# A change to a kernel

A Trainium2 kernel in raw Bass. Each change is traced through the code before it is run; then its result is given, and at the end why.

## The inputs

From the reference program:

~~~python
kernel_name = 'mk_adaln_d1_jaxref_r4_f8030c'
_drawn_inputs = setup_inputs
def setup_inputs(seed: int=0):
    np.random.seed(seed)
    _w = jnp.asarray
    def _L0_attn_setup():
        import jax, jax.numpy as jnp
        import numpy as np
        BATCH, SEQ, D_MODEL, D_STATE = (4, 1024, 512, 256)
        key = jax.random.key(seed)
        kx, kb, kc = jax.random.split(key, 3)
        x = jax.random.normal(kx, (BATCH, SEQ, D_MODEL), dtype=jnp.float32)
        B = jax.random.normal(kb, (D_STATE, D_MODEL), dtype=jnp.float32) * 0.01
        C = jax.random.normal(kc, (D_MODEL, D_STATE), dtype=jnp.float32) * 0.01
        D = jnp.zeros((D_MODEL,), dtype=jnp.float32)
        return {'x': x, 'B': B, 'C': C, 'D': D}
    _L0_attn_in = _L0_attn_setup()
    def _L0_ffn_setup():
        import jax, jax.numpy as jnp
        import numpy as np
        E = 8
        K = 2
        DIM = 512
        INTER = 352
        N_SHARED = 2
        STD = 0.02
        key = jax.random.key(seed)
        ks = jax.random.split(key, 9)
        B, S = (2, 512)
        return {'x': jax.random.normal(ks[0], (B, S, DIM), dtype=jnp.float32), 'gate_w': jax.random.normal(ks[1], (E, DIM), dtype=jnp.float32) * STD, 'router_bias': jnp.zeros((E,), dtype=jnp.float32), 'W1': jax.random.normal(ks[2], (E, DIM, INTER), dtype=jnp.float32) * STD, 'W3': jax.random.normal(ks[3], (E, DIM, INTER), dtype=jnp.float32) * STD, 'W2': jax.random.normal(ks[4], (E, INTER, DIM), dtype=jnp.float32) * STD, 'sw1': jax.random.normal(ks[5], (N_SHARED * INTER, DIM), dtype=jnp.float32) * STD, 'sw3': jax.random.normal(ks[6], (N_SHARED * INTER, DIM), dtype=jnp.float32) * STD, 'sw2': jax.random.normal(ks[7], (DIM, N_SHARED * INTER), dtype=jnp.float32) * STD}
    _L0_ffn_in = _L0_ffn_setup()
    _L0_c = _w((lambda *s: np.random.randn(*s).astype(np.float32) * 0.05)(1, 512))
    _L0_wmod = _w((lambda *s: np.random.randn(*s).astype(np.float32) * 0.05)(512, 6 * 512) * 512 ** (-0.5))
    _d = {'L0_attn_x': _L0_attn_in['x'], 'L0_attn_B': _L0_attn_in['B'], 'L0_attn_C': _L0_attn_in['C'], 'L0_attn_D': _L0_attn_in['D'], 'L0_ffn_gate_w': _L0_ffn_in['gate_w'], 'L0_ffn_router_bias': _L0_ffn_in['router_bias'], 'L0_ffn_W1': _L0_ffn_in['W1'], 'L0_ffn_W3': _L0_ffn_in['W3'], 'L0_ffn_W2': _L0_ffn_in['W2'], 'L0_ffn_sw1': _L0_ffn_in['sw1'], 'L0_ffn_sw3': _L0_ffn_in['sw3'], 'L0_ffn_sw2': _L0_ffn_in['sw2'], 'L0_c': _L0_c, 'L0_wmod': _L0_wmod}
    _x0 = _d['L0_attn_x']
    _d['L0_attn_x'] = jax.random.normal(jax.random.fold_in(jax.random.key(seed), 1), (1, 2048, 512), dtype=_x0.dtype)
    del _x0
    return _d
def setup_inputs(seed=0):
    import zlib
    import numpy as np
    out = dict(_drawn_inputs(seed))
    spreads = {'L0_attn_D': (0.0, 0.325), 'L0_ffn_router_bias': (0.0, 0.8)}
    factors = {'L0_attn_B': 6.532,
     'L0_attn_C': 6.521,
     'L0_ffn_gate_w': 8.0,
     'L0_ffn_W1': 7.96,
     'L0_ffn_W3': 7.806,
     'L0_ffn_W2': 7.794,
     'L0_ffn_sw1': 3.999,
     'L0_ffn_sw3': 3.911,
     'L0_ffn_sw2': 3.904}
    for name, (base, spread) in spreads.items():
        noise = np.random.default_rng([zlib.crc32(name.encode()), seed]).standard_normal(out[name].shape)
        drawn = base * np.exp(spread * noise) if base else spread * noise
        out[name] = jnp.asarray(drawn.astype(out[name].dtype))
    for name, factor in factors.items():
        out[name] = (out[name] * factor).astype(out[name].dtype)
    return out
~~~

## The kernel

This version passes the check below. Parts that the changes do not touch are left out, as marked.

~~~python
from contextlib import ExitStack
import concourse.bass as bass
from concourse import mybir
F32 = mybir.dt.float32
F32R = mybir.dt.float32r
BF16 = mybir.dt.bfloat16
I32 = mybir.dt.int32
U32 = mybir.dt.uint32
ALU = mybir.AluOpType
ACT = mybir.ActivationFunctionType
AX = mybir.AxisListType
P = 128
T, D, N, F, E = 2048, 512, 256, 352, 8
KD, KN = D // P, N // P
NT = T // P
NP = NT // 2
KF = -(-F // P)
FP = KF * P
UP = 2 * F
WSZ = KD * UP + KF * D
WDN = KD * UP
PIECES = [(0, WDN // 2), (WDN // 2, WDN), (WDN, WSZ)]
NW = len(PIECES)
SMAX = 2 * T // P + E
# ... lines 25 to 31 stand in the diff
EPS = 1e-5
BIG = 3.0e38
_sizes = [("ident", P), ("tri", P), ("ones", P), ("io", 2 * E), ("io8", 2 * E), ("eoff", E),
          ("steps", SMAX), ("thr", NT), ("even", SMAX // 2), ("jseq", E + 2), ("jseq0", E + 2),
          ("par", E + 4)]
COL, _at = {}, 0
for _n, _s in _sizes:
    COL[_n] = (_at, _at + _s)
    _at += _s
CW = _at
TB_ROW, TB_OFF = 0, SMAX
TB_NEED = TB_OFF + SMAX + 1
TB_ORDER = TB_NEED + SMAX + 1
# ... lines 45 to 50 left out
def build(nc, x, ccol, wmod, bt, ct, dvec, gwt, rb, w_all, consts, out):
# ... lines 52 to 54 left out
    with ExitStack() as ctx:
        def sb(name, shape, dt=F32):
            return ctx.enter_context(nc.sbuf_tensor(name, shape, dt))
        def sem(name):
            return ctx.enter_context(nc.semaphore(name))
        bank = [ctx.enter_context(nc.psum_tensor(f"bank{i}", [P, 512], F32)) for i in range(8)]
        cst = sb("cst", [P, CW])
        def const(name):
            return cst[:, COL[name][0]:COL[name][1]]
        ident = const("ident")
        tri_b = sb("tri_b", [P, P], BF16)
        ones_b = sb("ones_b", [P, P], BF16)
        x_all = sb("x_all", [P, NT, D])
# ... lines 68 to 88 left out
        thi = sb("thi", [P, KD, 2 * P], F32R)
        tlo = sb("tlo", [P, KD, 2 * P], F32R)
        st = sb("st", [P, KN, 2 * P])
        shi = sb("shi", [P, KN, 2 * P], F32R)
        slo = sb("slo", [P, KN, 2 * P], F32R)
        xtf = sb("xtf", [P, 2, D])
        bn1 = sb("bn1", [P, 2, 6])
        bn2 = sb("bn2", [P, 2, 6])
        mv1 = sb("mv1", [P, 2, 2])
        mv2 = sb("mv2", [P, 2, 2])
        ve1 = sb("ve1", [P, 2])
        ve2 = sb("ve2", [P, 2])
        rs1 = sb("rs1", [P, 2])
# ... lines 102 to 113 stand in the diff
        sw = sb("sw", [P, 2, NT])
        den = sb("den", [P, NT])
        wts = sb("wts", [P, NT, 2])
        pos = sb("pos", [P, NT, 2])
        nE = sb("nE", [P, E])
        idx = [[sb(f"idx{j}{k}", [P, 1], U32) for k in range(2)] for j in range(2)]
        tr = sb("tr", [1, SMAX])
        ev = sb("ev", [1, SMAX // 2])
        ti = sb("ti", [1, TBW], I32)
        tl = sb("tl", [P, E])
        cum = sb("cum", [P, E])
        base = sb("base", [P, E])
        ne = sb("ne", [1, E])
# ... lines 127 to 141 left out
        btr = xtf[:, :, :].rearrange("p b d -> p (b d)").rearrange("p (k n) -> p k n", k=KD)
# ... lines 143 to 145 left out
        ring = [x_all[:, NT // 2 + r * KD:NT // 2 + (r + 1) * KD, :] for r in range(2)] + [
# ... lines 147 to 176 left out
        s_tanh = sem("s_tanh")
# ... lines 178 to 191 left out
        s_rt = sem("s_rt")
# ... lines 193 to 209 left out
        def iterations(eng, body, first=0):
            for it in range(first, 5):
                body(it, it, it)
            with eng.Fori(5, NP) as it:
                body(it, 5, NP - 1)
            for it in range(NP, NP + 4):
# ... lines 216 to 230 left out
        def pairs_of_b(eng):
            return eng.value_load(ti[0:1, TB_ITERS:TB_ITERS + 1], min_val=NP - 2, max_val=SMAX // 2 - 2) + 2
        def is_last(lo):
            return int(lo == NP + 2)
        def live(lag, lo, hi):
            return lo - lag >= 0 and hi - lag < NP
        def routes(lo, hi):
            return lo - 4 >= 0 and hi - 4 < NP - 1
# ... lines 239 to 243 left out
        def steps(eng, iters, step):
# ... lines 245 to 253 left out
            with eng.Fori(2, NP - 1) as c:
                for j in range(2):
                    step(iters + c, j, c, False)
            for j in range(2):
                step(iters + (NP - 1), j, NP - 1, j == 1)
        @block.sync
        def _(sp):
# ... lines 261 to 275 left out
            sp.dma_start(dbc, dvec.to_broadcast([P, D])).then_inc(l_attn, 16)
# ... lines 277 to 284 left out
            sp.dma_start(rbias[:, :], rb.to_broadcast([P, E])).then_inc(l_gate, 16)
            sp.wait_ge(pchain, 3)
            sp.dma_start(ys[SMIN * P:, :].rearrange("(s p) d -> p s d", p=P),
                         zrow[:, :].unsqueeze(1).to_broadcast([P, SMAX - SMIN, D])).then_inc(s_pad, 16)
# ... lines 289 to 292 left out
            def body(it, lo, hi):
# ... lines 294 to 301 left out
                if is_last(lo):
                    sp.wait_ge(s_nat, NP * 16)
                    sp.wait_ge(s_xd, NP)
                    sp.dma_start(hrow[1], hs[(NP - 1) * 2 * P:NP * 2 * P, :].rearrange("(b p) d -> p b d", p=P)
# ... lines 306 to 319 left out
            sp.wait_ge(s_scat, 64 * NP)
# ... lines 321 to 323 left out
            sp.wait_ge(s_h2T, NP)
# ... lines 325 to 360 left out
            with sp.Fori(1, NP - 2) as c:
# ... lines 362 to 364 left out
            next_c(iters + (NP - 2), 0, NT - 1)
            store_out(NP - 3, 1)
            for c in (NP - 2, NP - 1):
                for j in range(2):
                    store_out(c, j)
            for j in range(2):
                sp.wait_ge(q["C", "ydma"][j], 16 * NP)
        @block.gpsimd
        def _(pool):
# ... lines 374 to 394 left out
            def with_d(it, lo, hi):
                if live(1, lo, hi):
# ... lines 397 to 400 left out
                    for j in range(2):
                        pool.tensor_tensor(tmpa[:, j, :], tbuf[:, j, :], a12[:, 0, :], ALU.mult).then_inc(s_xa, 1)
                    pool.wait_ge(s_xa, p * 2 + 2)
                    for j in range(2):
                        pool.tensor_tensor(tmpa[:, j, :], tmpa[:, j, :], a12[:, 1, :], ALU.add).then_inc(s_xb, 1)
                    pool.wait_ge(s_xb, p * 2 + 2)
                    xp = x_all[:, bass.ds(p * 2, 2), :]
                    pool.tensor_tensor(xp, xp, tmpa[:, :, :], ALU.add).then_inc(s_xd, 1)
            def body(it, lo, hi):
                if lo > 1:
                    with_d(it, lo, hi)
                if live(2, lo, hi):
                    p = it - 2
                    pool.wait_ge(s_st2, p * 2 + 2)
                    pool.tensor_tensor(ve2[:, :], mv2[:, :, 1], eps_t[:, :], ALU.add).then_inc(s_ve2, 1)
# ... lines 416 to 419 left out
                if live(0, lo, hi):
                    pool.wait_ge(s_st1, it * 2 + 2)
                    pool.tensor_tensor(ve1[:, :], mv1[:, :, 1], eps_t[:, :], ALU.add).then_inc(s_ve1, 1)
# ... lines 423 to 431 left out
                def scatter(p, last):
                    landed, known = 16 if last else value(pool, p * 16 + 16), value(pool, p * KR + KR)
                    pool.wait_ge(s_fold, 1)
                    pool.wait_ge(s_hrow[last], landed)
                    pool.wait_ge(s_rt, known)
                    for j in range(2):
                        for k in range(2):
                            pool.indirect_dma_start(
                                xs[:, :], bass.IndirectOffsetOnAxis(ap=idx4[last][:, 2 * j + k:2 * j + k + 1], axis=0),
                                hrow[last][:, j, :], None).then_inc(s_scat, 16)
                if is_last(lo):
                    scatter(it - 4, 0)
                    scatter(it - 3, 1)
                if routes(lo, hi) and not is_last(lo):
                    scatter(it - 4, 0)
                if lo in (NP, NP + 1):
                    low(1, WSZ, [[0, 1], [2]][lo - NP])
# ... lines 449 to 451 left out
            for n in range(KN):
                pool.tensor_tensor(cga[:, n, :], cga[:, n, :], mods[:, 2, :], ALU.mult).then_inc(s_cga, 1)
            pool.tensor_tensor(a12[:, 0, :], dbc, mods[:, 2, :], ALU.mult).then_inc(s_a12, 1)
            pool.wait_ge(s_a12, 1)
            pool.tensor_tensor(a12[:, 1, :], a12[:, 0, :], mods[:, 0, :], ALU.mult).then_inc(s_a12, 1)
            pool.wait_ge(s_a12, 2)
            pool.tensor_tensor(a12[:, 0, :], a12[:, 0, :], mods[:, 1, :], ALU.mult).then_inc(s_a12, 1)
# ... lines 459 to 464 left out
            pool.tensor_tensor(down_a, down_a, mods[:, 5, :].unsqueeze(1).to_broadcast([P, KF, D]),
                               ALU.mult).then_inc(s_w2g, 1)
# ... lines 467 to 474 left out
            fetch(table(TB_ORDER + 1, 0, E), 0, lambda: pool.wait_ge(q["A", "dn"], NT))
# ... lines 476 to 488 left out
            def gather(i, j, first):
# ... lines 490 to 494 left out
                for k, dst in ((0, tbuf), (1, xtf)):
# ... lines 496 to 500 left out
            with pool.Fori(1, NP) as i:
# ... lines 502 to 504 left out
        def _(act):
            def hidden(p, j, lo):
# ... lines 507 to 511 left out
                if not is_last(lo):
# ... lines 513 to 524 left out
            def body(it, lo, hi):
# ... lines 526 to 533 left out
                                       ACT.Copy).then_inc(s_thi, 1)
                    if lo == 1:
                        first_weights(0)
                        first_weights(1)
                if live(3, lo, hi):
                    p = it - 3
                    act.wait_ge(s_h2T, p + 1)
                    if lo > 3:
                        act.wait_ge(q["A", "up"], p * 2)
                    for j in range(2):
                        act.activation(xah[:, j, :], bank[4 + j][:, :], ACT.Copy).then_inc(q["A", "xhi"], 1)
                        if is_last(lo):
                            act.activation(xtf[:, j, :], bank[4 + j][:, :], ACT.Copy).then_inc(s_xtf, 1)
# ... lines 547 to 553 stand in the diff
                    hidden(p, 0, lo)
                if live(1, lo, hi):
                    p = it - 1
                    act.wait_ge(s_stp, p + 1)
                    if lo > 1:
                        act.wait_ge(s_slo, p)
                    else:
                        act.wait_ge(s_fold, 1)
                        act.wait_ge(s_a12, 1)
                    for n in range(KN):
                        act.activation(st[:, n, :], bank[6][:, n * 2 * P:(n + 1) * 2 * P], ACT.Tanh,
                                       bias=bsa[:, n:n + 1]).then_inc(s_tanh, 1)
                    act.wait_ge(s_tanh, p * 2 + 2)
# ... lines 567 to 569 left out
                if is_last(lo):
                    pad(act, E - PAD_ACT, E, s_pad_act)
                if live(3, lo, hi):
                    hidden(it - 3, 1, lo)
                    if not is_last(lo):
                        p = it - 3
                        act.wait_ge(s_lg, p * 2 + 2)
                        act.activation(sc[:, bass.ds(p * 2, 2), :], lg[:, bass.ds(p * 2, 2), :],
# ... lines 578 to 580 left out
            def modulation(i):
                m = WM[i]
                act.wait_ge(s_mod, i + 1)
                act.activation(mods[:, m, :], bank[i % 2][:, :], ACT.Identity,
                               bias=const("ones")[:, 0:1] if m in (1, 4) else zrow[:, 0:1]).then_inc(s_modc, 1)
# ... lines 586 to 619 left out
            act.wait_ge(s_stp, NP)
# ... lines 621 to 625 left out
        def _(pe):
            def product(dst, pairs):
                n = len(pairs)
                for m, (ah, al, bh, bl) in enumerate(pairs):
                    pe.matmul(dst, ah, bh, start=(m == 0), stop=False)
                    pe.matmul(dst, ah, bl, start=False, stop=False)
                    mm = pe.matmul(dst, al, bh, start=False, stop=(m == n - 1))
                return mm
            def modulation(i):
# ... lines 635 to 637 left out
                for k in range(KD):
                    mm = pe.matmul(bank[i % 2][:, :], silb[k], ring[i % 4][:, k, :],
                                   start=(k == 0), stop=(k == KD - 1))
                mm.then_inc(s_mod, 1)
# ... lines 642 to 645 left out
            for j in range(2):
                for k in range(KD):
                    mm = pe.transpose(bank[4 + j][:, k * P:(k + 1) * P], mods[:, j, k * P:(k + 1) * P], ident)
            mm.then_inc(s_colT, 1)
# ... lines 650 to 652 left out
            for n in range(KN):
                for k in range(KD):
                    mm = pe.matmul(bank[6][:, n:n + 1], btr[:, k, n * P:(n + 1) * P],
                                   cols[:, 0, k:k + 1], start=(k == 0), stop=(k == KD - 1))
            mm.then_inc(s_bsaT, 1)
            def transposes(dst, src):
                for k in range(KD):
                    mm = pe.transpose(dst[:, k * P:(k + 1) * P], src[:, k * P:(k + 1) * P], ident)
                return mm
            def up(sec, i, j, off, there=None):
                xh, xl = (xah, xal) if sec == "A" else (xbh, xbl)
                pe.wait_ge(q[sec, "xlo"], i * 2 + (j + 1))
                for m in range(KD):
# ... lines 666 to 668 left out
                    for h in range(2):
# ... lines 670 to 677 left out
                        mm = pe.matmul(dst, xl[:, j, a], wh, start=False, stop=(m == KD - 1))
                mm.then_inc(q[sec, "up"], 1)
            def down(sec, i, j, off, to, there=None):
# ... lines 681 to 683 left out
                for m in range(KF):
# ... lines 685 to 687 left out
                    dst = bank[to + j][:, :]
                    pe.matmul(dst, gth[:, a], wh, start=(m == 0), stop=False)
                    pe.matmul(dst, gth[:, a], wl, start=False, stop=False)
                    mm = pe.matmul(dst, gtl[:, a], wh, start=False, stop=(m == KF - 1))
                mm.then_inc(q[sec, "dn"], 1)
            def turn_g(dst):
                for m in range(KF):
                    mm = pe.transpose(dst[:, m * P:(m + 1) * P], gbuf[:, m * P:(m + 1) * P], ident)
                return mm
            def body(it, lo, hi):
                if live(1, lo, hi):
# ... lines 699 to 705 left out
                    for j in range(2):
                        mm = transposes(bank[2 + j], tbuf[:, j, :])
                    mm.then_inc(s_tT, 1)
                if live(3, lo, hi):
# ... lines 710 to 713 left out
                    for j in range(2):
                        mm = transposes(bank[4 + j], h2[:, j, :])
                    mm.then_inc(s_h2T, 1)
                if live(2, lo, hi):
                    p = it - 2
                    pe.wait_ge(s_slo, p + 1)
                    if lo > 2:
                        pe.wait_ge(s_x1, p * 2)
                    if lo == 3:
                        pe.wait_ge(s_modc, 6)
                    if lo > 3:
                        pe.wait_ge(q["A", "y"], (it - 4) * 2 + 1)
                    for j in range(2):
                        t = slice(j * P, (j + 1) * P)
                        mm = product(bank[j][:, :], [(shi[:, n, t], slo[:, n, t], chi[:, n, :], clo[:, n, :])
                                                     for n in range(KN)])
                    mm.then_inc(s_at, 1)
                def last_tile():
# ... lines 732 to 755 stand in the diff
                        pe.wait_ge(s_gwl, 1)
                    if live(1, lo, hi):
                        pe.wait_ge(s_tlo, (it - 1) * 2 + 2)
                    if lo > 3:
                        pe.wait_ge(q["A", "g"], (it - 3) * 2)
                        pe.wait_ge(s_lg, (it - 3) * 2)
                    up("A", it - 3, 0, 0)
                if live(2, lo, hi):
                    pe.wait_ge(s_x1, (it - 2) * 2 + 2)
# ... lines 765 to 771 stand in the diff
                    else:
                        pe.wait_ge(q["A", "xhi"], (it - 3) * 2 + 2)
                    pe.wait_ge(q["A", "g"], (it - 3) * 2 + 1)
                    turn_g(bank[4]).then_inc(q["A", "gt"], 1)
                if live(1, lo, hi):
                    p = it - 1
                    pe.wait_ge(s_thi, p * 2 + 2)
                    pe.wait_ge(s_tlo, p * 2 + 2)
                    if lo > 1:
                        pe.wait_ge(s_tanh, p * 2)
                    for n in range(KN):
                        t = slice(n * P, (n + 1) * P)
                        mm = product(bank[6][:, n * 2 * P:(n + 1) * 2 * P],
                                     [(bhi[:, k, t], blo[:, k, t], thi[:, k, :], tlo[:, k, :]) for k in range(KD)])
                    mm.then_inc(s_stp, 1)
                if live(3, lo, hi):
                    if not is_last(lo):
                        pe.wait_ge(s_lg, (it - 3) * 2 + 1)
                    up("A", it - 3, 1, 0)
                if live(3, lo, hi):
                    p = it - 3
                    if lo > 3:
                        pe.wait_ge(q["A", "y"], (it - 4) * 2 + 1)
                    if lo == hi == 3:
                        pe.wait_ge(w_ready, NW)
                    down("A", p, 0, 0, 0)
# ... lines 798 to 804 stand in the diff
            pe.wait_ge(s_foldc, 1)
            pe.wait_ge(s_modc, 5)
            pe.wait_ge(l_gate, 32)
            body(2, 2, 2)
            pe.wait_ge(s_x1, 2)
            modulation(5)
            iterations(pe, body, 3)
            def turn(i, j):
                pe.wait_ge(q["S", "xin"][j], i * 16 + 16)
                transposes(bank[j], xin[:, j, :]).then_inc(q["S", "xt"], 1)
            off_b = [pe.alloc_register(f"off_b{j}") for j in range(2)]
            need_up = [pe.alloc_register(f"need_up{k}") for k in range(2)]
# ... lines 817 to 823 left out
            def step(i, j, c, end):
                first, last = isinstance(i, int) and end, not isinstance(i, int) and end
                off = pe.snap(off_b[j], min_val=0, max_val=WSZ)
                if not last:
# ... lines 828 to 850 left out
            pe.wait_ge(q["A", "y"], NT)
            pe.wait_ge(q["A", "glo"], NT)
            pe.wait_ge(s_tlo, NT)
            pe.wait_ge(s_tanh, NT)
# ... lines 855 to 857 left out
            pe.wait_ge(q["C", "y"], NT - 2)
            down("S", iters + (NP - 1), 1, pe.snap(off_b[1], min_val=0, max_val=WSZ), 5)
        @block.vector
        def _(dve):
            count = [0]
            def link(ins, wait=True):
                count[0] += 1
                ins.then_inc(chain, 1)
                if wait:
                    dve.wait_ge(chain, count[0])
            dve.wait_ge(l_small, 32)
            link(dve.tensor_copy(tri_b[:, :], const("tri")))
            link(dve.tensor_copy(ones_b[:, :], const("ones")))
            dve.wait_ge(s_sil, 1)
            for k in range(KD):
                dve.tensor_scalar(silb[k], const("ones"), sil[:, k:k + 1], None, ALU.mult).then_inc(s_silb, 1)
            def guard(m, t, done):
                g, t1, t2 = mods[:, m, :], t[:, 0, :], t[:, 1, :]
                link(dve.tensor_scalar(t1, g, 0.0, 2.0, ALU.is_ge, ALU.mult))
# ... lines 877 to 883 stand in the diff
                if lo > 3 or j:
                    dve.wait_ge(q["A", "gt"], p * 2 + j)
                dve.tensor_tensor(gbuf[:, 0:F], s1[:, :], bank[3][:, 0:F], ALU.mult).then_inc(q["A", "g"], 1)
            def low_a(p, j, lo):
                dve.wait_ge(q["A", "ghi"], p * 2 + (j + 1))
                dve.tensor_tensor(gtl[:, :], bank[4 + j][:, 0:FP], gth[:, :].bitcast(F32),
                                  ALU.subtract).then_inc(q["A", "glo"], 1)
            def finish_a(p, j, lo):
                dve.wait_ge(q["A", "dn"], p * 2 + (j + 1))
                xt = x_all[:, bass.ds(p * 2 + j, 1), :].rearrange("p a d -> p (a d)")
                dve.tensor_tensor(xt, bank[j][:, :], xt, ALU.add).then_inc(q["A", "y"], 1)
# ... lines 895 to 902 stand in the diff
                        ins = dve.tensor_tensor(sel[:, :, :], sc[:, pair, :],
# ... lines 904 to 935 stand in the diff
                        ins = dve.tensor_scalar(rows_of_pair, pos[:, pair, :], 0.0, None, ALU.add)
                    ins.then_inc(s_rt, 1)
            r0 = slice(0, 1)
            S, J = SMAX, E + 2
            one = const("ones")[r0, 0:E]
            tl0 = tl[r0, :]
            total, last_n = cum[r0, E - 1:E], ordn[:, E - 1:E]
            steps_c = const("steps")[r0, :]
            def over(v, n):
                return v[r0, :].unsqueeze(1).to_broadcast([1, n, E])
            def per(c, n):
                return c.unsqueeze(2).to_broadcast([1, n, E])
# ... lines 948 to 950 left out
            nums = xtf[r0, 0, 0:S * E].rearrange("o (s e) -> o s e", e=E)
            done, used = (state[r0, S * E + n * J * E:S * E + (n + 1) * J * E].rearrange("o (s e) -> o s e", e=E)
                          for n in range(2))
            def table_rows():
                dve.wait_ge(s_rt, NP * KR)
                link(dve.tensor_tensor(nE[:, :], rbase[:, :], const("eoff"), ALU.subtract))
                b3 = big3[:, 0:E * NT].rearrange("p (e t) -> p e t", e=E)
                link(dve.tensor_tensor(b3, nE[:, :].unsqueeze(2).to_broadcast([P, E, NT]),
                                       const("thr").unsqueeze(1).to_broadcast([P, E, NT]), ALU.is_gt), False)
                dve.tensor_copy(ti[:, TB_N:TB_N + E], nE[r0, :]).then_inc(s_cnt, 1)
                dve.wait_ge(chain, count[0])
                link(dve.tensor_reduce(tl[:, :], b3, AX.X, ALU.add))
                link(dve.tensor_scalar(ne[:, :], tl0, 1.0, None, ALU.min), False)
                link(dve.tensor_tensor_scan(cum[:, :], const("ones")[:, 0:E], tl[:, :], 0.0, ALU.mult, ALU.add), False)
                link(dve.tensor_scalar(rmt[:, :], tl0, -float(P), float(R), ALU.mult, ALU.add))
                link(dve.tensor_copy(ne[:, 0:1], one[:, 0:1]), False)
                link(dve.tensor_tensor(ge, per(steps_c, S), over(cum, S), ALU.is_ge))
                link(dve.tensor_tensor_scan(ordn[:, :], one, ne[:, :], 0.0, ALU.mult, ALU.add), False)
                link(dve.tensor_tensor(rows, ge, over(rmt, S), ALU.mult), False)
                link(dve.tensor_tensor(nums, ge, over(ne, S), ALU.mult))
                link(dve.tensor_reduce(tr[:, :], rows, AX.X, ALU.add), False)
                link(dve.tensor_reduce(tq[:, 0:S], nums, AX.X, ALU.add), False)
                link(dve.tensor_copy(tq[:, S:S + 1], last_n))
                dve.scalar_tensor_tensor(ti[:, TB_ROW:TB_ROW + S], steps_c, float(P), tr[:, :],
                                         ALU.mult, ALU.add).then_inc(s_row, 1)
            def table_rest():
                link(dve.tensor_scalar(tqi[:, :], tq[:, :], 1.0, None, ALU.add), False)
                link(dve.tensor_scalar(ti[:, TB_NEED:TB_NEED + S], tq[:, 0:S], float(NW), float(NW),
                                       ALU.mult, ALU.add), False)
                link(dve.tensor_scalar(ti[:, TB_NEED + S:TB_NEED + S + 1], last_n, float(NW), float(NW),
                                       ALU.mult, ALU.add), False)
                link(dve.tensor_scalar(ev[:, :], const("even")[r0, :], total, None, ALU.is_lt))
                link(dve.tensor_scalar(tqi[:, :], tqi[:, :], 1, None, ALU.bitwise_and), False)
                link(dve.tensor_reduce(tr[:, 0:1], ev[:, :], AX.X, ALU.add), False)
                link(dve.tensor_tensor(done, over(ordn, J), per(const("jseq")[r0, :], J), ALU.is_lt), False)
                link(dve.tensor_tensor(used, over(ordn, J), per(const("jseq0")[r0, :], J), ALU.is_le))
                link(dve.tensor_scalar(ti[:, TB_OFF:TB_OFF + S + 1], tqi[:, :], float(WSZ), None, ALU.mult), False)
                link(dve.tensor_scalar(ti[:, TB_ITERS:TB_ITERS + 1], tr[:, 0:1], -2.0, None, ALU.add), False)
                link(dve.tensor_scalar(ti[:, TB_JEND:TB_JEND + 1], last_n, 2.0, None, ALU.add), False)
                link(dve.tensor_tensor(used, used, over(tl, J), ALU.mult))
                link(dve.tensor_reduce(tr[:, 1:1 + J], done, AX.X, ALU.add), False)
                link(dve.tensor_reduce(tr[:, 1 + J:1 + 2 * J], used, AX.X, ALU.add))
                dve.tensor_copy(ti[:, TB_ORDER:TB_ORDER + J], tr[:, 1:1 + J])
                dve.tensor_scalar(ti[:, TB_FIN:TB_FIN + J], tr[:, 1 + J:1 + 2 * J], 1.0, None,
                                  ALU.max).then_inc(s_tab, 1)
            def first_weights(k):
                dve.wait_ge(s_w0, k + 1)
                (low_, raw_), (high_, _) = of_slot_a(wlo, wlo_a, k), of_slot_a(whi, whi_a, k)
                dve.tensor_tensor(low_, raw_, high_.bitcast(F32), ALU.subtract).then_inc(w_ready, 1)
            def body(it, lo, hi):
                def between(*which):
                    if routes(lo, hi) and not is_last(lo):
                        route(it - 4, lo, *which)
                if live(1, lo, hi):
                    p = it - 1
                    dve.wait_ge(s_thi, p * 2 + 2)
                    if lo > 1:
                        dve.wait_ge(s_stp, p)
                    for j in range(2):
                        t = slice(j * P, (j + 1) * P)
                        dve.tensor_tensor(tlo[:, :, t], bank[2 + j][:, :].rearrange("p (k m) -> p k m", k=KD),
                                          thi[:, :, t].bitcast(F32), ALU.subtract).then_inc(s_tlo, 1)
                if live(3, lo, hi):
                    p = it - 3
                    for j in range(2):
                        if is_last(lo):
                            dve.wait_ge(s_xtf, j + 1)
                        else:
# ... lines 1019 to 1021 left out
                if live(2, lo, hi):
# ... lines 1023 to 1025 left out
                    for j in range(2):
                        xt = x_all[:, bass.ds(p * 2 + j, 1), :].rearrange("p a d -> p (a d)")
                        dve.tensor_tensor(xt, bank[j][:, :], xt, ALU.add).then_inc(s_x1, 1)
# ... lines 1029 to 1039 left out
                    for j in range(2):
                        xt = x_all[:, bass.ds(p * 2 + j, 1), :].rearrange("p a d -> p (a d)")
                        dve.bn_stats(bn2[:, j, :], xt).then_inc(s_bn2, 1)
                if live(0, lo, hi):
                    done = value(dve, it * 2 + 2)
                    dve.wait_ge(l_small, 32)
                    dve.wait_ge(s_bn1, done)
                    for j in range(2):
                        dve.bn_aggr(mv1[:, j, :], bn1[:, j, :]).then_inc(s_st1, 1)
                if live(2, lo, hi):
                    done = value(dve, (it - 2) * 2 + 2)
                    dve.wait_ge(l_small, 32)
                    dve.wait_ge(s_bn2, done)
# ... lines 1053 to 1060 stand in the diff
                between(1)
                if live(2, lo, hi):
                    p = it - 2
                    dve.wait_ge(s_st2, p * 2 + 2)
                    if lo > 2:
                        dve.wait_ge(s_h2T, p)
                        dve.wait_ge(s_nat, p * 16)
                    for j in range(2):
                        xt = x_all[:, bass.ds(p * 2 + j, 1), :].rearrange("p a d -> p (a d)")
                        dve.scalar_tensor_tensor(h2[:, j, :], xt, mv2[:, j, 0:1], mods[:, 4, :],
                                                 ALU.subtract, ALU.mult).then_inc(s_u, 1)
                        between(2 + j)
                else:
                    between(2, 3)
                if live(4, lo, hi):
                    finish_a(it - 4, 1, lo)
                between(4)
                if live(2, lo, hi):
                    p = it - 2
                    dve.wait_ge(s_rs2, p + 1)
                    dve.wait_ge(s_u, p * 2 + 2)
                    for j in range(2):
                        dve.scalar_tensor_tensor(h2[:, j, :], h2[:, j, :], rs2[:, j:j + 1], mods[:, 3, :],
                                                 ALU.mult, ALU.add).then_inc(s_h2, 1)
                        between(5 + j)
                else:
# ... lines 1087 to 1093 stand in the diff
                        dve.wait_ge(s_tT, it)
                        dve.wait_ge(s_xa, it * 2)
                    for j in range(2):
# ... lines 1097 to 1105 stand in the diff
                if live(1, lo, hi):
                    p = it - 1
                    dve.wait_ge(s_shi, p + 1)
# ... lines 1109 to 1115 stand in the diff
                    first_weights(2)
                if live(3, lo, hi):
                    product_a(it - 3, 1, lo)
                if live(3, lo, hi):
# ... lines 1120 to 1126 stand in the diff
            link(dve.tensor_copy(rbase[:, :], const("eoff")))
            link(dve.tensor_copy(ti[:, TB_PAR:TB_PAR + E + 4], const("par")[0:1, :]))
            dve.wait_ge(s_colT, 1)
            for j in range(2):
                cv = bank[4 + j][:, :].rearrange("p (k m) -> p k m", k=KD)[:, :, 0]
                ins = dve.tensor_copy(cols[:, j, :], cv)
                ins.then_inc(s_cols, 1) if j == 0 else link(ins)
            dve.wait_ge(l_attn, 48)
            for k in range(KD):
                dve.tensor_scalar(bhi[:, k, :], btr[:, k, :], cols[:, 1, k:k + 1], None, ALU.mult).then_inc(s_bhi, 1)
            for k in range(KD):
                dve.wait_ge(s_bhi, k + 1)
                dve.scalar_tensor_tensor(blo[:, k, :], btr[:, k, :], cols[:, 1, k:k + 1],
                                         bhi[:, k, :].bitcast(F32), ALU.mult, ALU.subtract)
# ... lines 1141 to 1157 left out
            guard(5, xtf, s_gb)
            dve.wait_ge(s_gb, 1)
            link(dve.memset(gbuf[:, F:FP], 0.0))
            body(3, 3, 3)
            for g in range(2, 4):
                dve.wait_ge(l_x[g], 16)
            body(4, 4, 4)
            with dve.Fori(5, NP) as it:
                body(it, 5, NP - 1)
            for it in range(NP, NP + 4):
                body(it, it, it)
            def routed():
                ty = state[:, 0:NT * E].rearrange("p (t e) -> p t e", e=E)
                yp = state[:, NT * E:NT * E + NT]
                link(dve.tensor_tensor(base[:, :], cum[:, :], tl[:, :], ALU.subtract))
# ... lines 1173 to 1181 stand in the diff
                link(dve.tensor_tensor(den[:, :], sw[:, 0, :], sw[:, 1, :], ALU.add))
                link(dve.tensor_scalar(den[:, :], den[:, :], 1e-12, None, ALU.max))
                link(dve.reciprocal(den[:, :], den[:, :]))
                for k in range(2):
                    link(dve.tensor_tensor(wts[:, :, k], sw[:, k, :], den[:, :], ALU.mult))
            def lows(i, j):
                dve.wait_ge(q["S", "xhi"], i * 2 + (j + 1))
                dve.tensor_tensor(xbl[:, j, :], bank[j][:, :], xbh[:, j, :].bitcast(F32),
                                  ALU.subtract).then_inc(q["S", "xlo"], 1)
            def offsets(c, j, first):
                if not first:
                    dve.wait_ge(s_gath[j], c * 32)
                for k in range(2):
                    dve.tensor_copy(idx[j][k][:, :], pos[:, bass.ds(c * 2 + j, 1), k]).then_inc(q["C", "idx"], 1)
            def finish(i, c, j):
# ... lines 1197 to 1205 left out
                dve.scalar_tensor_tensor(y, tbuf[:, j, :], w[0], bank[5 + j][:, :],
                                         ALU.mult, ALU.add).then_inc(q["C", "y"], 1)
                dve.wait_ge(q["C", "y"], n)
                dve.scalar_tensor_tensor(y, xtf[:, j, :], w[1], y, ALU.mult, ALU.add).then_inc(s_c2, 1)
                dve.wait_ge(s_c2, n)
                dve.tensor_tensor(y, y, mods[:, 5, :], ALU.mult).then_inc(s_c3, 1)
                dve.wait_ge(s_c3, n)
                dve.tensor_tensor(y, y, xt, ALU.add).then_inc(s_c4, 1)
            def step(i, j, c, end):
                first, last = isinstance(i, int) and end, not isinstance(i, int) and end
                if not last:
# ... lines 1217 to 1223 left out
                dve.tensor_tensor(gbuf[:, 0:F], s1[:, :], bank[3][:, 0:F], ALU.mult).then_inc(q["S", "g"], 1)
# ... lines 1225 to 1229 left out
                if c is not None and not (isinstance(c, int) and c + j == 0):
                    finish(i - 1 + j, c - 1 + j, 1 - j)
                    if not last:
                        offsets(c + j, 1 - j, False)
            dve.wait_ge(s_stp, NP)
# ... lines 1235 to 1240 left out
            dve.wait_ge(q["A", "y"], NT)
            steps(dve, iters, step)
            finish(iters + (NP - 1), NP - 1, 1)
def kernel(L0_attn_x, L0_attn_B, L0_attn_C, L0_attn_D, L0_ffn_gate_w, L0_ffn_router_bias, L0_ffn_W1,
# ... lines 1245 to 1263 left out
    const = np.zeros((P, CW), f)
    def put(name, v):
        const[:, COL[name][0]:COL[name][1]] = v
# ... lines 1267 to 1269 left out
    put("io", np.tile(np.arange(E), 2))
    put("io8", np.tile(np.arange(E) + E, 2))
    put("eoff", np.arange(E) * R)
    put("steps", np.arange(SMAX))
    put("thr", np.arange(NT) * P)
# ... lines 1275 to 1278 left out
    arrays = {
# ... lines 1280 to 1288 left out
        "consts": const,
# ... lines 1290 to 1298 left out
~~~

## The check

Each version is built for the chip and then run in the instruction-level simulator with its race detector on. The run must end, and the outputs must be finite and agree with the reference within bounds. A version can fail by a data race, a semaphore race, a deadlock, NaN or inf, wrong values, a read of memory that it has not written, or a refusal by the build. The simulator fills memory that was never written with NaN and refuses most reads of bytes that still belong to an earlier tile. The race detector takes semaphore waits and drains, with what follows from them, as order. Queue order serves between TensorE's matmuls and transposes, except in the row-tile case below; on another engine it does not order a compute instruction's write after an earlier compute instruction's read, whatever the distance. It also counts as data races, when nothing orders them, two engines on one PSUM bank and 32-partition quadrant, reads included; two matmuls from different row tiles of one tiling mode into one bank and quadrant; and two Pool instructions in which different Q7 cores both read or both write the same 16 partitions, the cores being counted from each operand's start partition. A wait on an engine's compute instruction covers its earlier compute instructions. Most reads of SBUF or PSUM bytes last written under another tensor's name are refused, padding included.

## Change 1, to the kernel above

~~~diff
--- before.py
+++ after.py
@@ -25,7 +25,7 @@
 SMIN = 2 * T // P
 R = T + P
 PAD_ACT = 3
-KR = 20
+KR, KM, KB = 12, 6, 9
 UPA = UP + E
 SH = KD * E
 SHARED_A, SHARED_B = E + 1, E
@@ -102,12 +102,13 @@
         rs2 = sb("rs2", [P, 2])
         sc = sb("sc", [P, NT, E])
         lg = sb("lg", [P, NT, E])
-        oh = [sb("oh1", [P, NT, E]), sb("oh2", [P, NT, E])]
+        oh = sb("oh", [P, NT, 2, E])
         sel = sb("sel", [P, 2, E])
-        ra = sb("ra", [P, 2, E])
+        ahead = sb("ahead", [P, 2, E, 2 * E])
+        lower = sb("lower", [P, E, E])
+        rank = sb("rank", [P, 2, E])
+        ra = sb("ra", [P, 2, 2, E])
         rc = sb("rc", [P, 2, E])
-        rm = sb("rm", [P, 2])
-        ri = sb("ri", [P, 2])
         mask = sb("mask", [P, 2, E], BF16)
         rbase = sb("rbase", [P, E])
         idx4 = [sb(f"idx4{b}", [P, 4], U32) for b in range(2)]
@@ -547,7 +548,7 @@
                     if is_last(lo):
                         act.wait_ge(s_gate, 1)
                         act.activation(sc[:, bass.ds(p * 2, 2), :],
-                                       bank[7][:, 0:2 * E].rearrange("p (b e) -> p b e", b=2),
+                                       bank[6][:, 0:2 * E].rearrange("p (b e) -> p b e", b=2),
                                        ACT.Sigmoid).then_inc(s_sc, 1)
                     if lo == 3:
                         first_weights(2)
@@ -732,24 +733,24 @@
                     if lo > 4:
                         pe.wait_ge(q["A", "y"], (it - 4) * 2)
                     down("A", it - 4, 1, 0, 0)
-                def ranks(p):
-                    pe.wait_ge(s_rt, p * KR + 13)
+                def ranks(p, to):
+                    pe.wait_ge(s_rt, p * KR + KM)
                     at_, all_ = 2 * E, 4 * E
-                    pe.matmul(bank[7][:, at_:at_ + 2 * E], tri_b[:, :], mask[:, :, :], start=True, stop=False)
-                    pe.matmul(bank[7][:, at_ + E:at_ + 2 * E], ones_b[:, :], mask[:, 0, :], start=False, stop=True)
-                    pe.matmul(bank[7][:, all_:all_ + E], ones_b[:, :], mask[:, 0, :], start=True, stop=False)
-                    pe.matmul(bank[7][:, all_:all_ + E], ones_b[:, :], mask[:, 1, :],
+                    pe.matmul(to[:, at_:at_ + 2 * E], tri_b[:, :], mask[:, :, :], start=True, stop=False)
+                    pe.matmul(to[:, at_ + E:at_ + 2 * E], ones_b[:, :], mask[:, 0, :], start=False, stop=True)
+                    pe.matmul(to[:, all_:all_ + E], ones_b[:, :], mask[:, 0, :], start=True, stop=False)
+                    pe.matmul(to[:, all_:all_ + E], ones_b[:, :], mask[:, 1, :],
                               start=False, stop=True).then_inc(s_rank, 1)
                 if is_last(lo):
                     last_tile()
-                    ranks(it - 4)
                     pe.wait_ge(s_xtf, 2)
-                    pe.wait_ge(s_rt, (it - 4) * KR + 15)
+                    pe.wait_ge(s_tanh, NP * 2)
                     for j in range(2):
                         for k in range(KD):
-                            mm = pe.matmul(bank[7][:, j * E:(j + 1) * E], xtf[:, j, k * P:(k + 1) * P],
+                            mm = pe.matmul(bank[6][:, j * E:(j + 1) * E], xtf[:, j, k * P:(k + 1) * P],
                                            gw[:, k, :], start=(k == 0), stop=(k == KD - 1))
                     mm.then_inc(s_gate, 1)
+                    ranks(it - 4, bank[7])
                 if live(3, lo, hi):
                     if lo == hi == 3:
                         pe.wait_ge(w_ready, NW - 1)
@@ -765,7 +766,7 @@
                 if live(4, lo, hi) and not is_last(lo):
                     last_tile()
                 if is_last(lo):
-                    ranks(it - 3)
+                    ranks(it - 3, bank[6])
                 if live(3, lo, hi):
                     if is_last(lo):
                         pe.wait_ge(s_xtf, 2)
@@ -798,7 +799,7 @@
                     pe.wait_ge(q["A", "g"], p * 2 + 2)
                     turn_g(bank[5]).then_inc(q["A", "gt"], 1)
                 if routes(lo, hi) and not is_last(lo):
-                    ranks(it - 4)
+                    ranks(it - 4, bank[7])
             pe.wait_ge(s_fold, 1)
             body(1, 1, 1)
             modulation(4)
@@ -877,7 +878,10 @@
                 link(dve.scalar_tensor_tensor(t2, g, -1.0, g, ALU.mult, ALU.max))
                 link(dve.tensor_scalar(t2, t2, 0.25, None, ALU.max))
                 dve.scalar_tensor_tensor(g, t1, -1.0, t2, ALU.add, ALU.mult).then_inc(done, 1)
-            io, io8 = (const(n).rearrange("p (t e) -> p t e", e=E) for n in ("io", "io8"))
+            first8 = const("io")[:, 0:E]
+            which2 = const("io")[:, 0:2].unsqueeze(1).unsqueeze(3).to_broadcast([P, 2, 2, E])
+            link(dve.tensor_tensor(lower[:, :, :], first8.unsqueeze(1).to_broadcast([P, E, E]),
+                                   first8.unsqueeze(2).to_broadcast([P, E, E]), ALU.is_lt))
             def product_a(p, j, lo):
                 n = p * 2 + (j + 1)
                 dve.wait_ge(q["A", "silu"], n)
@@ -895,8 +899,8 @@
             def route(p, lo, *which):
                 last = isinstance(p, int) and p == NP - 1
                 pair = bass.ds(p * 2, 2)
-                def of_both(t):
-                    return t[:, :].unsqueeze(2).to_broadcast([P, 2, E])
+                others = sel[:, :, :].unsqueeze(2).to_broadcast([P, 2, E, E])
+                own = sel[:, :, :].unsqueeze(3).to_broadcast([P, 2, E, E])
                 for n in which:
                     if n == 0:
                         dve.wait_ge(s_sc, p + 1)
@@ -904,32 +908,32 @@
                                                 rbias[:, :].unsqueeze(1).to_broadcast([P, 2, E]), ALU.add)
                     else:
                         dve.wait_ge(s_rt, p * KR + n)
-                    if n in (1, 7):
-                        ins = dve.tensor_reduce(rm[:, :], sel[:, :, :], AX.X, ALU.max)
-                    if n in (2, 8):
-                        ins = dve.tensor_tensor(ra[:, :, :], sel[:, :, :], of_both(rm), ALU.is_equal)
-                    if n in (3, 9):
-                        ins = dve.scalar_tensor_tensor(rc[:, :, :], ra[:, :, :], -float(E), io8, ALU.mult, ALU.add)
-                    if n in (4, 10):
-                        ins = dve.tensor_reduce(ri[:, :], rc[:, :, :], AX.X, ALU.min)
-                    if n in (5, 11):
-                        ins = dve.tensor_tensor(oh[n // 11][:, pair, :], io, of_both(ri), ALU.is_equal)
+                    if n == 1:
+                        ins = dve.tensor_tensor(ahead[:, :, :, E:2 * E], others, own, ALU.is_equal)
+                    if n == 2:
+                        ins = dve.tensor_tensor(ahead[:, :, :, 0:E], others, own, ALU.is_gt)
+                    if n == 3:
+                        ins = dve.tensor_tensor(ahead[:, :, :, E:2 * E], ahead[:, :, :, E:2 * E],
+                                                lower[:, :, :].unsqueeze(1).to_broadcast([P, 2, E, E]), ALU.mult)
+                    if n == 4:
+                        ins = dve.tensor_reduce(rank[:, :, :], ahead[:, :, :, :], AX.X, ALU.add)
+                    if n == 5:
+                        ins = dve.tensor_scalar(mask[:, :, :], rank[:, :, :], 2.0, None, ALU.is_lt)
                     if n == 6:
-                        ins = dve.scalar_tensor_tensor(sel[:, :, :], oh[0][:, pair, :], -BIG, sel[:, :, :],
-                                                       ALU.mult, ALU.add)
-                    if n == 12:
-                        ins = dve.tensor_tensor(mask[:, :, :], oh[0][:, pair, :], oh[1][:, pair, :], ALU.add)
-                    if n == 13:
+                        ins = dve.tensor_tensor(oh[:, pair, :, :], rank[:, :, :].unsqueeze(2).to_broadcast([P, 2, 2, E]),
+                                                which2, ALU.is_equal)
+                    if n == 7:
                         dve.wait_ge(s_rank, p + 1)
-                        ins = dve.tensor_tensor(rc[:, :, :], bank[7][:, 2 * E:4 * E].rearrange("p (t e) -> p t e", e=E),
+                        ins = dve.tensor_tensor(rc[:, :, :], bank[6 if last else 7][:, 2 * E:4 * E].rearrange("p (t e) -> p t e", e=E),
                                                 rbase[:, :].unsqueeze(1).to_broadcast([P, 2, E]), ALU.add)
-                    if n == 14:
-                        ins = dve.tensor_tensor(rbase[:, :], bank[7][:, 4 * E:5 * E], rbase[:, :], ALU.add)
-                    if n in (15, 17):
-                        ins = dve.tensor_tensor(ra[:, :, :], rc[:, :, :], oh[(n - 15) // 2][:, pair, :], ALU.mult)
-                    if n in (16, 18):
-                        ins = dve.tensor_reduce(pos[:, pair, (n - 16) // 2], ra[:, :, :], AX.X, ALU.add)
-                    if n == 19:
+                    if n == 8:
+                        ins = dve.tensor_tensor(rbase[:, :], bank[6 if last else 7][:, 4 * E:5 * E], rbase[:, :], ALU.add)
+                    if n == 9:
+                        ins = dve.tensor_tensor(ra[:, :, :, :], rc[:, :, :].unsqueeze(2).to_broadcast([P, 2, 2, E]),
+                                                oh[:, pair, :, :], ALU.mult)
+                    if n == 10:
+                        ins = dve.tensor_reduce(pos[:, pair, :], ra[:, :, :, :], AX.X, ALU.add)
+                    if n == 11:
                         if lo > 4 and not last:
                             dve.wait_ge(s_scat, p * 64)
                         rows_of_pair = idx4[last][:, :].rearrange("p (t k) -> p t k", k=2)
@@ -1053,8 +1057,9 @@
                     for j in range(2):
                         dve.bn_aggr(mv2[:, j, :], bn2[:, j, :]).then_inc(s_st2, 1)
                 if is_last(lo):
-                    route(it - 4, lo, *range(KR))
-                    route(it - 3, lo, *range(13))
+                    route(it - 4, lo, *range(KM + 1))
+                    route(it - 3, lo, *range(KM + 1))
+                    route(it - 4, lo, *range(KM + 1, KR))
                 between(0)
                 if live(3, lo, hi):
                     product_a(it - 3, 0, lo)
@@ -1087,7 +1092,6 @@
                     between(5, 6)
                 if live(3, lo, hi) and not is_last(lo):
                     low_a(it - 3, 0, lo)
-                between(7, 8)
                 if live(0, lo, hi):
                     dve.wait_ge(s_rs1, it + 1)
                     if lo > 0:
@@ -1097,9 +1101,6 @@
                         xt = x_all[:, bass.ds(it * 2 + j, 1), :].rearrange("p a d -> p (a d)")
                         dve.tensor_scalar(tbuf[:, j, :], xt, mv1[:, j, 0:1], rs1[:, j:j + 1],
                                           ALU.subtract, ALU.mult).then_inc(s_t, 1)
-                        between(9 + 2 * j, 10 + 2 * j)
-                else:
-                    between(9, 10, 11, 12)
                 if lo == 1:
                     first_weights(0)
                     first_weights(1)
@@ -1109,7 +1110,7 @@
                     dve.tensor_tensor(slo[:, :, :], st[:, :, :], shi[:, :, :].bitcast(F32),
                                       ALU.subtract).then_inc(s_slo, 1)
                 if is_last(lo):
-                    route(it - 3, lo, *range(13, KR))
+                    route(it - 3, lo, *range(KM + 1, KR))
                     low_a(it - 3, 0, lo)
                     table_rows()
                 if lo == 3:
@@ -1120,7 +1121,7 @@
                     finish_a(it - 3, 0, lo)
                 if live(3, lo, hi):
                     low_a(it - 3, 1, lo)
-                between(*range(13, KR))
+                between(*range(KM + 1, KR))
                 if is_last(lo):
                     table_rest()
             body(0, 0, 0)
@@ -1173,9 +1174,9 @@
                 link(dve.scalar_tensor_tensor(base[:, :], base[:, :], float(P), const("eoff"),
                                               ALU.mult, ALU.subtract))
                 for k in range(2):
-                    link(dve.tensor_tensor(ty, oh[k][:, :, :], sc[:, :, :], ALU.mult))
+                    link(dve.tensor_tensor(ty, oh[:, :, k, :], sc[:, :, :], ALU.mult))
                     link(dve.tensor_reduce(sw[:, k, :], ty, AX.X, ALU.add))
-                    link(dve.tensor_tensor(ty, oh[k][:, :, :], base[:, :].unsqueeze(1).to_broadcast([P, NT, E]),
+                    link(dve.tensor_tensor(ty, oh[:, :, k, :], base[:, :].unsqueeze(1).to_broadcast([P, NT, E]),
                                            ALU.mult))
                     link(dve.tensor_reduce(yp, ty, AX.X, ALU.add))
                     link(dve.tensor_tensor(pos[:, :, k], pos[:, :, k], yp, ALU.add))
~~~

### Trace

1. Hunks in order.
   - `KR` goes from 20 to 12; `KM = 6` and `KB = 9` are new.
   - SBUF: `oh` becomes one `[P, NT, 2, E]` tensor. `ahead`, `lower` and `rank` are added, `ra` grows, and `rm` and `ri` go.
   - ACT, last trip: `sc` is read from `bank[6]` instead of `bank[7]`.
   - PE: `ranks(p, to)` waits `p * KR + KM`. The last-trip gate product goes to `bank[6]` after `s_tanh`. `ranks(it - 4, bank[7])` follows it, and `ranks(it - 3, bank[6])` comes later.
   - The ordinary `ranks` uses `bank[7]`.
   - DVE setup: `first8`, `which2`, and `lower` through `link`.
   - `route`: 12 steps, numbered 0 to 11, semaphore `s_rt`, buffers `sel`, `ahead`, `rank`, `mask`, `oh`, `rc`, `rbase`, `ra`, `pos`, `idx4`.
   - Last trip: steps 0..6 of pair `it-4`, steps 0..6 of pair `it-3`, then steps 7..11 of `it-4`; later steps 7..11 of `it-3`.
   - The `between` calls at 7..12 are removed, and the tail becomes 7..11.
   - `routed()` indexes `oh[:, :, k, :]`.

2. Space. `ahead` is 2*8*16*4 = 1024 bytes per partition, `lower` 256 and `rank` 64. `ra` gains 64, `rm` and `ri` free 16, and `oh` is unchanged at 16*2*8*4 = 1024. Growth is under 1.5 KiB. The total cannot be formed because many allocations are left out.

3. Is the new ranking right? `others` varies along the last axis, e', and `own` along e. So `ahead[.., 0:E]` counts sel[e'] > sel[e]. `lower[e, e']` is `first8[e'] < first8[e]`, that is e' < e, so ties go to the lower index. `rank` 0 and 1 match the former max and lowest-index choice, `mask` is `rank < 2`, and `oh` k compares with 0 and 1 taken from `io[:, 0:2]`. The arithmetic closes.

4. Are the operands legal? Steps 1, 2, 3, 6 and 9 have three free dims in each tensor, for example `[P, 2, E, E]`. The Trainium skill's page on DVE scalar operands gives tensor-tensor three 3-D patterns, so these fit. Step 4 reduces `[P, 2, E, 16]` to `[P, 2, E]` in fp32. Steps 7 and 8 take only one PSUM input each. `lower` reads `cst` after `dve.wait_ge(l_small, 32)` and is waited for by `link`. No refusal is visible here.

5. Ordinary pair, p = 0 at it = 4. `between(0)`, `between(1)`, `between(2)`, `between(3)`, `between(4)`, `between(5)` and `between(6)` cover 0..6. When `live(2)` is false the `else` branches supply `between(2, 3)` and `between(5, 6)`. The tail supplies 7..11. The total is 12 increments, equal to `KR`. Step n, from 1 on, waits `p*12 + n`, which is exactly the count of its predecessors.

6. Does `mask` close for ordinary pairs? Step 5 raises `s_rt` to `p*12 + 6`, and PE waits for `p * KR + KM`, the same value. PE reads `mask` and increments `s_rank`; step 7 waits `s_rank >= p+1`. Step 5 of pair p+1 follows that wait, so the overwrite is ordered. `ahead` is last read by step 4, and step 5's wait covers that. `sel` is last read by step 2, covered by step 3's wait. `rc` and `ra` are covered by the waits of steps 10 and 11.

7. Middle trip, it = 7, p = 3. Steps run from `s_rt` 36 to 48. `ranks(3, bank[7])` waits 42. The scatter on Pool waits `p*12 + 12` = 48. This is consistent.

8. Bank 7 between DVE steps 7 and 8 and PE's next use of it: other writers may stand in lines left out, so no finding is drawn. The reads still lie at the tail of the trip, where the old steps 13 and 14 were, and while `live(1)` holds the next trip's `up` comes behind `s_tlo`, whose increments DVE issues after those reads.

9. Last trip: `is_last` is lo == NP + 2 = 10, with NT = 16 and NP = 8. The trip is `body(it, it, it)` from a Python range, so it is the integer 10. Pair it-4 is 6 and pair it-3 is 7. Trips 4..9 have fully routed pairs 0..5, leaving `s_rt` = 6*12 = 72.

10. `route(it - 4, lo, *range(KM + 1))` with p = 6: step 0 waits `s_sc >= 7` and brings the count to 73. Steps 1..6 wait 73..78, each met in turn. After step 6 the count is 79.

11. `route(it - 3, lo, *range(KM + 1))` with p = 7: step 0 waits only `s_sc >= 8`, then raises `s_rt` to 80. Step 1 executes `dve.wait_ge(s_rt, p * KR + n)` = 7*12 + 1 = 85. Does anything else supply the missing five? The printed increment of `s_rt` is `ins.then_inc(s_rt, 1)` inside `route` on DVE. The five missing increments belong to steps 7..11 of pair 6, issued by the third call, `route(it - 4, lo, *range(KM + 1, KR))`, later in the same DVE program. DVE sits at the wait of 85 with the count at 80 and never reaches that call.

12. Could step 0 of pair 7 itself be held instead? It needs `s_sc` = 8 from ACT, which needs `s_gate` from PE. PE's gate product waits for `s_xtf` 2 and `s_tanh` 16, and no longer for a route step. If it is met, step 11's stall follows; if anything held it, DVE would stall one step sooner. Either way the trip does not end.

13. Bank 6 hand-off on the last trip: `pe.wait_ge(s_tanh, NP * 2)` covers ACT's last tanh reads of bank 6 before the gate matmuls. ACT then reads the gate under `s_gate`. `ranks(it - 3, bank[6])` would wait 7*12 + 6 = 90, never reached. `ranks(it - 4, bank[7])` waits 78, reached at step 5 of pair 6, and its write to bank 7 has no printed conflicting reader at that time.

14. A further suspicion: step 5 of pair 7 would rewrite `mask` with no wait on `s_rank` 7, while `ranks(it - 4, ...)` may still read it. That would be a race by the code order. It lies behind the wait of 85, though, so it is never executed.

15. The followers of the stall: the final `route` tail, `table_rows()`, `s_row`, `s_tab`, and Pool's `scatter(6, 0)` waiting for `s_rt` 84 all hang on DVE. No other engine can release it.

16. Weighing: the `mask` overlap is only possible and unreachable. The `s_rt` wait of 85 against a count of 80 is certain on every schedule. The forecast is that the run stops in the last routing trip with DVE waiting on its own later instructions.

Verdict before the run: it deadlocks (chance of passing: 3 in 100).

### Result

The version deadlocked.

~~~text
DeadlockException: Deadlock detected!
simulate(): machine quiescent with 19 timeline(s) still parked — deadlock:
  Core 0: DVE waits for an instruction of its own.
  The program has branches, so an instruction said to be still to come may never run.
  Core 0: DVE is stuck at I-5645 (TensorTens
~~~

## Trying a fix

Step 11 found this: I-5645, a DVE instruction in the cut message, is likely pair 7's step 1, held at 85 with `s_rt` at 80. Pair 6's steps 7 to 11 must come first; that also puts its `s_rank` wait before the `mask` rewrite of step 14.

~~~diff
--- before.py
+++ after.py
@@ -1058,7 +1058,6 @@
                         dve.bn_aggr(mv2[:, j, :], bn2[:, j, :]).then_inc(s_st2, 1)
                 if is_last(lo):
-                    route(it - 4, lo, *range(KM + 1))
+                    route(it - 4, lo, *range(KR))
                     route(it - 3, lo, *range(KM + 1))
-                    route(it - 4, lo, *range(KM + 1, KR))
                 between(0)
                 if live(3, lo, hi):
~~~

Pair 6 now takes `s_rt` from 72 to 84, so pair 7's waits from 85 are met in turn. The new wait for `s_rank` 7 ahead of pair 7 needs PE's gate product, which waits only for `s_xtf` and `s_tanh`, both free of these steps. `ranks(it - 3, bank[6])` starts at 90, after `s_sc` 8 covered ACT's read of that bank. The remaining risk is a later user of bank 6 in left-out lines; the printed wait for `q["A", "y"]` at `NT` speaks against it. Chance of passing: 88 in 100.

The patched version passed the check.

The pass confirms that the patch cures the deadlock; it was not run on a chip. It gives up only the start of pair 7's ranking before pair 6's tail, which would need recounted waits on `s_rt`, and either an order of pair 7's rewrite of `mask` after PE's read of it, for example by a wait for `s_rank` 7, or a second `mask`. The forecast's "waits only for" is too narrow: `last_tile()`, ahead of the gate product, also waits for `q["A", "y"]`. For later users of bank 6 the forecast leaned on left-out lines.

## Why change 1 failed

The deciding rule comes from the code: `p * KR + n` can be met only if every step of the earlier pairs is issued first on the one DVE queue. Before the change, `route(it - 4, lo, *range(KR))` stood ahead of `route(it - 3, lo, *range(13))` and kept that order. By the code, a chip would hang too, since nothing else printed raises `s_rt` (not run).

The trace in hindsight. The forecast before the run was right, and step 11 decided it. Step 12 left open whether step 0 was held instead; the wait on an instruction of DVE's own fits step 1, since step 0 waits for ACT. Step 8 left bank 7 open, because writers of it may stand in left-out lines. The build accepted the operands of step 4 and the space that step 2 left open. The `mask` rewrite of step 14 was a second fault by the code, which the deadlock hid and no run showed. The patched version lacks it, because step 7 of pair 6 waits for `s_rank` 7 before pair 7 begins.

To carry over. When steps that share one cumulative semaphore are interleaved, recount each wait such as `p * KR + n`, on every engine, against the new program order of the increments. A wait on the queue that issues the increments can be met only by those issued before it.
